# A change to a kernel

A Trainium2 kernel in raw Bass. Each change is traced through the code before it is run; then its result is given, and at the end why.

## The inputs

From the reference program:

~~~python
kernel_name = 'mk_xattn_ffn_d1_seqx_r4_d9d9d3'
~~~

The reference program's inputs, by name, type and shape:

~~~text
x: float32 [16, 256, 512]
ctx_2048: float32 [16, 256, 512]
L0_ffn_gate_up_packed: int32 [2816, 64]
L0_ffn_gate_up_scales: float16 [4, 2816]
L0_ffn_down_packed: int32 [512, 176]
L0_ffn_down_scales: float16 [11, 512]
~~~

## The kernel

This version passes the check below. Parts that the changes do not touch are left out, as marked.

~~~python
import concourse.bass as bass
from concourse import mybir
from contextlib import ExitStack
F32 = mybir.dt.float32
F32R = mybir.dt.float32r
F16 = mybir.dt.float16
F8 = mybir.dt.float8e4
U32 = mybir.dt.uint32
ALU = mybir.AluOpType
ACT = mybir.ActivationFunctionType
AXIS_X = mybir.AxisListType.X
P = 128
ROWS_PER_BATCH = 256
J = ROWS_PER_BATCH // P
RT = 2 * J
LN_EPS = 1e-5
RMS_EPS = 1e-6
WEIGHT_UNIT = 64.0
XN2_UNIT = 1024.0
def xattn_ffn_kernel(nc, x, ctx_in, gu_packed, gu_scales, dn_packed, dn_scales, out):
    B, S, D = x.shape
    I = dn_scales.shape[0] * P
    G = D // P
    T = I // P
    WG = P // 8
    MACROS = B // 2
    MACRO_ROWS = RT * P
    x_rows = x.rearrange("b s d -> (b s) d")
    ctx_rows = ctx_in.rearrange("b s d -> (b s) d")
    out_rows = out.rearrange("b s d -> (b s) d")
    GROUP_SUMS = T * 2 * G
    HALF_SUMS = GROUP_SUMS // 2
    GU_CHUNKS = [(0, 4), (4, 8), (8, 11)]
    DN_CHUNKS = [(0, 4), (4, 8), (8, 11)]
    CHUNK_WORDS = 2 * 4 * D // 8
    es = ExitStack()
    with es:
        def sb(name, shape, dt):
            return es.enter_context(nc.sbuf_tensor(name, shape, dt))
        def sem(name):
            return es.enter_context(nc.semaphore(name))
        gateupT = sb("gateupT", [P, G, 2, I], F16)
        with ExitStack() as scratch:
            def tmp(name, shape, dt):
                return scratch.enter_context(nc.sbuf_tensor(name, shape, dt))
            gu_words = tmp("gu_words", [P, 2 * T, D // 8], U32)
            gu_raised = tmp("gu_raised", [P, 2, CHUNK_WORDS], U32)
            gu_magnitudes = tmp("gu_magnitudes", [P, 2, 2, CHUNK_WORDS], U32)
            gu_codes = tmp("gu_codes", [P, 2 * T * (D // 8), 2], U32)
        down_hi = sb("down_hi", [P, T, D], F32R)
        down_lo = sb("down_lo", [P, T, D], F32R)
        gu_scale = sb("gu_scale", [P, G, 2, T], F32)
        dn_scale = sb("dn_scale", [P, G, T], F32)
        ident32 = sb("ident32", [P, P], F32)
        ident16 = sb("ident16", [P, P], F16)
        nibble_ident = sb("nibble_ident", [P, P], F16)
        minus_half = sb("minus_half", [P, RT], F32)
        x_sb = [sb(f"x_sb{b}", [P, J, D], F32) for b in range(2)]
        ctx_sb = [sb(f"ctx_sb{b}", [P, J, D], F32) for b in range(2)]
        xn_hi = sb("xn_hi", [P, J, D], F32R)
        xn_lo = sb("xn_lo", [P, J, D], F32R)
        ctx_hi = sb("ctx_hi", [P, J, D], F32R)
        ctx_lo = sb("ctx_lo", [P, J, D], F32R)
        work = sb("work", [P, 2, D], F32)
        exp_hi = sb("exp_hi", [P, G, D], F32R)
        exp_lo = sb("exp_lo", [P, G, D], F32R)
        ctxT_hi = sb("ctxT_hi", [P, G, ROWS_PER_BATCH], F32R)
# ... lines 68 to 81 left out
        sq_sum = sb("sq_sum", [P, RT], F32)
        mean_sq = sb("mean_sq", [P, RT], F32)
        inv_rms = sb("inv_rms", [P, RT], F32)
        with ExitStack() as scratch:
            def tmp(name, shape, dt):
                return scratch.enter_context(nc.sbuf_tensor(name, shape, dt))
            dn_words = tmp("dn_words", [P, G, I // 8], U32)
            dn_raised = tmp("dn_raised", [P, 2, CHUNK_WORDS], U32)
            dn_magnitudes = tmp("dn_magnitudes", [P, 2, 2, CHUNK_WORDS], U32)
            dn_codes = tmp("dn_codes", [P, G * (I // 8), 2], U32)
            diag = tmp("diag", [P, 2, G, 4, P], F16)
            gu_scale_rows = tmp("gu_scale_rows", [G * 2 * T, P], F16)
            gu_scale_mixed = tmp("gu_scale_mixed", [G * 2 * T, P], F16)
            dn_scale_rows = tmp("dn_scale_rows", [T, D], F16)
        part_a = sb("part_a", [P, 2, MACRO_ROWS], F32)
        part_b = sb("part_b", [P, 2, MACRO_ROWS], F32)
        gate_up = sb("gate_up", [P, 2, MACRO_ROWS], F32)
        tanh_g = sb("tanh_g", [P, MACRO_ROWS], F32)
        h = sb("h", [P, MACRO_ROWS], F32)
        HBUF = 2
        h_hi = sb("h_hi", [P, HBUF, MACRO_ROWS], F32R)
        h_lo = sb("h_lo", [P, HBUF, MACRO_ROWS], F32R)
        x2_cur = sb("x2_cur", [P, RT, D], F32)
        square = sb("square", [P, D], F16)
        def is_first(m):
            return isinstance(m, int) and m == 0
        psD = [es.enter_context(nc.psum_tensor(f"psD{i}", [P, D], F32)) for i in range(RT)]
        psG = [es.enter_context(nc.psum_tensor(f"psG{i}", [P, D], F32)) for i in range(3)]
        psA = es.enter_context(nc.psum_tensor("psA", [P, D], F32))
        SUM_USES = GROUP_SUMS + G - 1
        def bank(a, b, i):
            if is_first(a):
                return ([psA, psG[2]] if b == 0 else [psG[0], psG[1]])[i]
            return psA
        def sum_bank(m, t, n):
            return psG[(m * SUM_USES + t * 2 * G + n) % 3]
        def turn_bank(a, k):
            return psG[(a * SUM_USES - (G - 1) + k) % 3] if k < G - 1 else psA
        x_in = [sem(f"x_in{b}") for b in range(2)]
        ctx_loaded = [sem(f"ctx_loaded{b}") for b in range(2)]
        gu_words_in = sem("gu_words_in")
        dn_words_in = sem("dn_words_in")
        scales_in = sem("scales_in")
        x2_copied = sem("x2_copied")
        out_stored = sem("out_stored")
        ident_made = sem("ident_made")
        orders_mixed = sem("orders_mixed")
        scales_turned = sem("scales_turned")
        scales_ready = sem("scales_ready")
        bits_masked = sem("bits_masked")
        decoded = sem("decoded")
        weights_turned = sem("weights_turned")
        gu_copied = sem("gu_copied")
        down_hi_done = sem("down_hi_done")
        down_lo_done = sem("down_lo_done")
        diag_made = sem("diag_made")
        ln1_stats = sem("ln1_stats")
        ln1_aggr = sem("ln1_aggr")
        ln1_var = sem("ln1_var")
# ... lines 141 to 180 left out
        def later(count):
            return not isinstance(count, int) or count > 0
        def mixed(t):
            return t.rearrange("p (w b h) -> p w h b", b=4, h=2)
        def unmixed(t):
            return t.rearrange("p (w h b) -> p w h b", h=2, b=4)
        def words_of(c):
            if c < len(GU_CHUNKS):
                t0, t1 = GU_CHUNKS[c]
                return gu_words[:, :, :].rearrange("p (k t) w -> p k (t w)", k=2)[:, :, t0 * 64:t1 * 64]
            g0, g1 = DN_CHUNKS[c - len(GU_CHUNKS)]
            return dn_words[:, :, g0 * WG:g1 * WG]
        def codes_of(c, half):
            if c < len(GU_CHUNKS):
                t0, t1 = GU_CHUNKS[c]
                codes = gu_codes[:, :, :].rearrange("p (k n) h -> p k n h", k=2)
                return codes[:, :, t0 * 64:t1 * 64, half]
            g0, g1 = DN_CHUNKS[c - len(GU_CHUNKS)]
            codes = dn_codes[:, :, :].rearrange("p (o n) h -> p o n h", o=G)
            return codes[:, :, g0 * WG:g1 * WG, half]
        def raised_of(c):
            return (gu_raised if c < len(GU_CHUNKS) else dn_raised)[:, c % 2, :]
        def magnitudes_of(c, half):
            return (gu_magnitudes if c < len(GU_CHUNKS) else dn_magnitudes)[:, c % 2, half, :]
        def gu_group(k, t, g):
            at = (k * T + t) * (D // 8) + g * WG
            return gu_codes[:, at:at + WG, :].rearrange("p w h -> p (w h)").bitcast(F8)
        def dn_group(o, g):
            at = o * (I // 8) + g * WG
            return dn_codes[:, at:at + WG, :].rearrange("p w h -> p (w h)").bitcast(F8)
        def down_users(m, t):
            before = t - HBUF if t >= HBUF else max(u for u in range(T) if u % HBUF == t % HBUF) - T
            return m * (T * RT) + (before + 1) * RT
        @block.sync
        def _(sp):
            def load_x(a, b):
                sp.dma_start(x_sb[b][:, :, :],
                             x_rows[bass.ds(a * MACRO_ROWS + b * ROWS_PER_BATCH, ROWS_PER_BATCH), :]
                             .rearrange("(j p) d -> p j d", p=P)).then_inc(x_in[b], 16)
            def load_ctx(a, b):
                sp.dma_start(ctx_sb[b][:, :, :],
                             ctx_rows[bass.ds(a * MACRO_ROWS + b * ROWS_PER_BATCH, ROWS_PER_BATCH), :]
                             .rearrange("(j p) d -> p j d", p=P)).then_inc(ctx_loaded[b], 16)
            def store(m):
                sp.wait_ge(final_done, m * RT + RT)
                sp.dma_start(out_rows[bass.ds(m * MACRO_ROWS, MACRO_ROWS), :].rearrange("(r p) d -> p r d", p=P),
                             x2_cur[:, :, :]).then_inc(out_stored, 16)
            def copy_x2(m):
                if later(m * 16):
                    sp.wait_ge(out_stored, m * 16)
                sp.wait_ge(x2_done, m * RT + RT)
                sp.dma_start(x2_cur[:, :, :], x2_new[:, :, :]).then_inc(x2_copied, 16)
            def next_loads(a):
                for b in range(2):
                    sp.wait_ge(x2_done, a * RT + J * (b + 1))
                    load_x(a + 1, b)
                sp.wait_ge(xn2_turned, a * G + G)
                for b in range(2):
                    load_ctx(a + 1, b)
# ... lines 240 to 264 left out
        def _(pe):
            def three_passes(bank, stationary, moving, first, last):
                (s_hi, s_lo), (m_hi, m_lo) = stationary, moving
                nc.tensor.matmul(bank, s_hi, m_hi, start=first, stop=False)
                nc.tensor.matmul(bank, s_lo, m_hi, start=False, stop=False)
                return nc.tensor.matmul(bank, s_hi, m_lo, start=False, stop=last)
            def scores(a, b, e):
                q = a * 2 + b
                pe.wait_ge(xn_lo_done, q * J + J)
                pe.wait_ge(ctx_lo_done, q * J + J)
                if is_first(a):
                    if e >= 2:
                        pe.wait_ge(exp_done, q * G + e - 1)
                elif e > 0:
                    pe.wait_ge(exp_done, q * G + e)
                elif b == 0:
                    pe.wait_ge(xT_lo_done, a * G)
                else:
                    pe.wait_ge(x2_done, q * J)
                for j in range(J):
                    last = three_passes(bank(a, b, e % 2)[:, :],
                                        (ctx_hi[:, j, e * P:(e + 1) * P], ctx_lo[:, j, e * P:(e + 1) * P]),
                                        (xn_hi[:, j, :], xn_lo[:, j, :]), j == 0, j == J - 1)
                last.then_inc(scores_done, 1)
            def turn_ctx(a, b, pair):
                q = a * 2 + b
                if is_first(a):
                    pe.wait_ge(exp_done, q * G + 3 + pair)
                elif pair == 0:
                    pe.wait_ge(exp_done, q * G + G)
                else:
                    pe.wait_ge(ctxT_lo_done, q * G + 2)
                if is_first(a) and b == 0 and pair == 0:
                    pe.wait_ge(ident_made, 4)
                for k in range(2):
                    for j in range(J):
                        e = 2 * pair + k
                        last = nc.tensor.transpose(bank(a, b, pair)[:, (k * J + j) * P:(k * J + j + 1) * P],
                                                   ctx_sb[b][:, j, e * P:(e + 1) * P], ident32[:, :])
                last.then_inc(ctx_turned, 1)
            def mix(a, b, j, e):
                q = a * 2 + b
                if e == 0:
                    pe.wait_ge(ctxT_lo_done, q * G + G)
                    pe.wait_ge(exp_lo_done, q * G + G)
                    if j > 0 and not is_first(a):
                        pe.wait_ge(x2_done, q * J + j)
                last = three_passes(bank(a, b, j)[:, :],
                                    (ctxT_hi[:, e, j * P:(j + 1) * P], ctxT_lo[:, e, j * P:(j + 1) * P]),
                                    (exp_hi[:, e, :], exp_lo[:, e, :]), e == 0, e == G - 1)
                if e == G - 1:
                    last.then_inc(mix_done, 1)
            def turn_xn2(a):
                pe.wait_ge(xn2_done, a * RT + RT)
                for k in range(G):
# ... lines 320 to 324 left out
                    for rt in range(RT):
                        last = nc.tensor.transpose(turn_bank(a, k)[:, rt * P:(rt + 1) * P],
                                                   ctx_sb[rt // J][:, rt % J, k * P:(k + 1) * P], ident32[:, :])
                    last.then_inc(xn2_turned, 1)
            def group_sum(m, t, n):
                k, g = n // G, n % G
# ... lines 331 to 341 left out
                nc.tensor.matmul(sum_bank(m, t, n)[:, :], w, xT_hi[:, g, :], start=True, stop=False)
                nc.tensor.matmul(sum_bank(m, t, n)[:, :], w, xT_lo[:, g, :], start=False, stop=True).then_inc(group_sums, 1)
            def down(m, t, rt):
                if rt == 0:
                    pe.wait_ge(h_lo_done, m * T + t + 1)
                if t == 0:
                    if later(m * RT - RT + rt + 1):
                        pe.wait_ge(final_done, m * RT - RT + rt + 1)
                if is_first(m) and t == 0 and rt == 0:
                    pe.wait_ge(down_lo_done, T)
                cols = slice(rt * P, (rt + 1) * P)
                three_passes(psD[rt][:, :], (h_hi[:, t % HBUF, cols], h_lo[:, t % HBUF, cols]),
                             (down_hi[:, t, :], down_lo[:, t, :]), t == 0, t == T - 1).then_inc(down_done, 1)
            def turn_scales():
                pe.wait_ge(scales_in, 32)
                pe.wait_ge(orders_mixed, 2)
                nc.tensor.matmul(psD[0][:, 0:G * 2 * T], gu_scale_mixed[:, :], ident16[0:G * 2 * T, 0:G * 2 * T],
                                 start=True, stop=True).then_inc(scales_turned, 1)
                for o in range(G):
                    last = nc.tensor.matmul(psD[1][:, o * T:(o + 1) * T], dn_scale_rows[:, o * P:(o + 1) * P],
                                            ident16[0:T, 0:T], start=True, stop=True)
                last.then_inc(scales_turned, 1)
            def turn_weights(c):
                pe.wait_ge(decoded, 2 * c + 2)
                if c == 0:
                    pe.wait_ge(scales_ready, 2)
                if c < len(GU_CHUNKS):
                    t0, t1 = GU_CHUNKS[c]
                    for i in range(2 * (t1 - t0)):
                        use = 2 * t0 + i
                        k, t = i // (t1 - t0), t0 + i % (t1 - t0)
                        if later(use - RT + 1):
                            pe.wait_ge(gu_copied, use - RT + 1)
                        for g in range(G):
                            last = nc.tensor.matmul(psD[use % RT][:, g * P:(g + 1) * P], gu_group(k, t, g),
                                                    nibble_ident[:, :], start=True, stop=True)
                        last.then_inc(weights_turned, 1)
                else:
                    g0, g1 = DN_CHUNKS[c - len(GU_CHUNKS)]
                    pe.wait_ge(diag_made, c - len(GU_CHUNKS) + 1)
                    for g in range(g0, g1):
                        use = 2 * T + g
                        if use - RT < 2 * T:
                            pe.wait_ge(gu_copied, use - RT + 1)
                        else:
                            pe.wait_ge(down_lo_done, g - RT + 1)
                        for o in range(G):
                            last = nc.tensor.matmul(psD[use % RT][:, o * P:(o + 1) * P], dn_group(o, g),
                                                    diag[:, (c - len(GU_CHUNKS)) % 2, o, g - g0, :],
                                                    start=True, stop=True)
                        last.then_inc(weights_turned, 1)
            def ffn(m, attend):
                first = is_first(m)
# ... lines 395 to 578 left out
                group_sum(m, 10, 7)
                down(m, 8, 1)
                down(m, 8, 2)
                if attend:
                    turn_xn2(m + 1)
                down(m, 8, 3)
            turn_scales()
            scores(0, 0, 0)
            scores(0, 0, 1)
            scores(0, 0, 2)
            turn_weights(0)
            scores(0, 0, 3)
            turn_ctx(0, 0, 0)
            turn_ctx(0, 0, 1)
            turn_weights(1)
            mix(0, 0, 0, 0)
            mix(0, 0, 0, 1)
            mix(0, 0, 0, 2)
            mix(0, 0, 0, 3)
            mix(0, 0, 1, 0)
            mix(0, 0, 1, 1)
# ... lines 600 to 628 left out
        def _(dve):
            def layer_norm_stats(src, mean_var, stats, names, q):
                stats_sem, aggr_sem = names
                for j in range(J):
                    nc.vector.bn_stats(stats[:, j, :], src(j)).then_inc(stats_sem, 1)
                dve.wait_ge(stats_sem, q * J + J)
                for j in range(J):
                    nc.vector.bn_aggr(mean_var[:, j, :], stats[:, j, :]).then_inc(aggr_sem, 1)
            def ln1(a, b):
                dve.wait_ge(x_in[b], a * 16 + 16)
                layer_norm_stats(lambda j: x_sb[b][:, j, :], mv1[:, J * b:J * b + J, :],
                                 bn[:, 0, J * b:J * b + J, :], (ln1_stats, ln1_aggr), a * 2 + b)
            def normalise1(a, b, j):
                q = a * 2 + b
                dve.wait_ge(rstd1_done, q + 1)
                if later(q * G):
                    dve.wait_ge(exp_lo_done, q * G)
                nc.vector.tensor_scalar(work[:, j, :], x_sb[b][:, j, :], mv1[:, J * b + j, 0:1],
                                        rstd1[:, J * b + j:J * b + j + 1],
                                        ALU.subtract, ALU.mult).then_inc(xn_done, 1)
            def maximum(a, b, e):
                q = a * 2 + b
                dve.wait_ge(scores_done, q * G + e + 1)
                nc.vector.tensor_reduce(neg_max[:, e:e + 1], bank(a, b, e % 2)[:, :], AXIS_X, ALU.max,
                                        negate=True).then_inc(max_done, 1)
            def inverse_sums(a, b):
                q = a * 2 + b
                dve.wait_ge(exp_done, q * G + G)
                nc.vector.reciprocal(inv_sum[:, :], exp_sum[:, :]).then_inc(inv_sum_done, 1)
            def split_ctxT(a, b, pair):
                q = a * 2 + b
                dve.wait_ge(ctx_turned, q * 2 + pair + 1)
                if pair == 0:
                    dve.wait_ge(inv_sum_done, q + 1)
                    if later(q * J):
                        dve.wait_ge(mix_done, q * J)
                dve.wait_ge(ctxT_hi_done, q * G + 2 * pair + 2)
                for k in range(2):
                    e = 2 * pair + k
                    nc.vector.scalar_tensor_tensor(out=ctxT_lo[:, e, :], in0=bank(a, b, pair)[:, k * 256:(k + 1) * 256],
                                                   scalar=inv_sum[:, e:e + 1], in1=ctxT_hi[:, e, :].bitcast(F32),
                                                   op0=ALU.mult, op1=ALU.subtract).then_inc(ctxT_lo_done, 1)
            def residual(a, b, j):
                q = a * 2 + b
                dve.wait_ge(mix_done, q * J + j + 1)
                if later(a * 16):
                    dve.wait_ge(x2_copied, a * 16)
                nc.vector.tensor_tensor(x2_new[:, J * b + j, :], bank(a, b, j)[:, :], x_sb[b][:, j, :],
                                        ALU.add).then_inc(x2_done, 1)
            def ln2(a, b):
                q = a * 2 + b
                dve.wait_ge(x2_done, q * J + J)
                layer_norm_stats(lambda j: x2_new[:, J * b + j, :], mv2[:, J * b:J * b + J, :],
                                 bn[:, 1, J * b:J * b + J, :], (ln2_stats, ln2_aggr), q)
            def normalise2(a, b, j):
                q = a * 2 + b
                dve.wait_ge(rstd2_done, q + 1)
                rt = J * b + j
                nc.vector.tensor_scalar(unmixed(ctx_sb[b][:, j, :]), mixed(x2_new[:, rt, :]), mv2[:, rt, 0:1],
                                        rstd2[:, rt:rt + 1], ALU.subtract, ALU.mult).then_inc(xn2_done, 1)
            def split_xT(a):
                for k in range(G):
                    dve.wait_ge(xT_hi_done, a * G + k + 1)
                    nc.vector.tensor_tensor(xT_lo[:, k, :], turn_bank(a, k)[:, :], xT_hi[:, k, :],
                                            ALU.subtract).then_inc(xT_lo_done, 1)
            def scale_odd(m, t, n):
                k, g = n // G, n % G
                half = m * HALF_SUMS + (t * 8 + n) // 2
                dve.wait_ge(group_sums, m * GROUP_SUMS + t * 8 + n + 1)
                dve.wait_ge(even_scaled, half + 1)
                part = (part_a if g == 1 else part_b)[:, k, :]
                nc.vector.scalar_tensor_tensor(out=part, in0=sum_bank(m, t, n)[:, :], scalar=gu_scale[:, g, k, t:t + 1],
                                               in1=part, op0=ALU.mult, op1=ALU.add).then_inc(odd_scaled, 1)
            def silu(m, t):
                dve.wait_ge(tanh_done, m * T + t + 1)
                if later(m * T + t):
                    dve.wait_ge(h_lo_done, m * T + t)
                nc.vector.scalar_tensor_tensor(out=h[:, :], in0=tanh_g[:, :], scalar=1.0, in1=gate_up[:, 0, :],
                                               op0=ALU.add, op1=ALU.mult).then_inc(silu_done, 1)
            def times_up(m, t):
                dve.wait_ge(gate_up_done, m * (2 * T) + 2 * t + 2)
                dve.wait_ge(silu_done, m * T + t + 1)
                nc.vector.tensor_tensor(h[:, :], h[:, :], gate_up[:, 1, :], ALU.mult).then_inc(h_done, 1)
            def mean_squares(m):
                dve.wait_ge(squares_done, m * RT + RT)
                nc.vector.tensor_scalar(mean_sq[:, :], sq_sum[:, :], 1.0 / D, RMS_EPS, ALU.mult,
                                        ALU.add).then_inc(mean_sq_done, 1)
            def last_mean_square(rt):
                dve.wait_ge(squares_done, (MACROS - 1) * RT + rt + 1)
                nc.vector.tensor_scalar(mean_sq[:, rt:rt + 1], sq_sum[:, rt:rt + 1], 1.0 / D, RMS_EPS, ALU.mult,
                                        ALU.add).then_inc(mean_sq_done, 1)
            def finish(m, rt):
                last = isinstance(m, int) and m == MACROS - 1
                dve.wait_ge(inv_rms_done, m + 1 + (rt if last else 0))
                dve.wait_ge(x2_copied, m * 16 + 16)
                nc.vector.scalar_tensor_tensor(out=x2_cur[:, rt, :], in0=psD[rt][:, :], scalar=inv_rms[:, rt:rt + 1],
                                               in1=x2_cur[:, rt, :], op0=ALU.mult, op1=ALU.add).then_inc(final_done, 1)
            def mix_orders():
                dve.wait_ge(ident_made, 4)
                nc.vector.tensor_copy(unmixed(nibble_ident[:, :]), mixed(ident16[:, :])).then_inc(orders_mixed, 1)
                dve.wait_ge(scales_in, 32)
                nc.vector.tensor_copy(unmixed(gu_scale_mixed[:, :]), mixed(gu_scale_rows[:, :])).then_inc(orders_mixed, 1)
            def decode(c):
                dve.wait_ge(gu_words_in if c < len(GU_CHUNKS) else dn_words_in, 16)
                words = words_of(c)
                a, n = words.shape[1], words.shape[2]
                def view(t):
                    return t[:, 0:a * n].rearrange("p (a n) -> p a n", a=a)
                if later(2 * c - 2):
                    dve.wait_ge(decoded, 2 * c - 2)
                nc.vector.tensor_scalar(view(raised_of(c)), words, 4, None,
                                        ALU.logical_shift_left).then_inc(bits_masked, 1)
                nc.vector.tensor_scalar(view(magnitudes_of(c, 0)), words, 2, 0x1C1C1C1C,
                                        ALU.logical_shift_left, ALU.bitwise_and).then_inc(bits_masked, 1)
                nc.vector.tensor_scalar(view(magnitudes_of(c, 1)), words, 2, 0x1C1C1C1C,
                                        ALU.logical_shift_right, ALU.bitwise_and).then_inc(bits_masked, 1)
                dve.wait_ge(bits_masked, 3 * c + 2)
                nc.vector.scalar_tensor_tensor(out=codes_of(c, 0), in0=view(raised_of(c)), scalar=0x80808080,
                                               in1=view(magnitudes_of(c, 0)), op0=ALU.bitwise_and,
                                               op1=ALU.bitwise_or).then_inc(decoded, 1)
                dve.wait_ge(bits_masked, 3 * c + 3)
                nc.vector.scalar_tensor_tensor(out=codes_of(c, 1), in0=words, scalar=0x80808080,
                                               in1=view(magnitudes_of(c, 1)), op0=ALU.bitwise_and,
                                               op1=ALU.bitwise_or).then_inc(decoded, 1)
            def down_rest(c, k):
                g0, g1 = DN_CHUNKS[c]
                for g in range(g0 + 2 * k, min(g0 + 2 * k + 2, g1)):
                    use = 2 * T + g
                    dve.wait_ge(down_hi_done, g + 1)
                    nc.vector.scalar_tensor_tensor(out=down_lo[:, g, :], in0=psD[use % RT][:, :], scalar=WEIGHT_UNIT,
                                                   in1=down_hi[:, g, :].bitcast(F32), op0=ALU.mult,
                                                   op1=ALU.subtract).then_inc(down_lo_done, 1)
            def gate_up_scales():
                dve.wait_ge(scales_turned, 1)
                turned = psD[0][:, 0:G * 2 * T].rearrange("p (g k t) -> p g k t", g=G, k=2)
                for k in range(2):
                    last = nc.vector.tensor_scalar(gu_scale[:, :, k, :], turned[:, :, k, :], (0.5 if k else 1.0) / XN2_UNIT, None,
                                                   ALU.mult)
                last.then_inc(scales_ready, 1)
            def down_scales():
                dve.wait_ge(scales_turned, 2)
                nc.vector.tensor_copy(dn_scale[:, :, :].rearrange("p o g -> p (o g)"),
                                      psD[1][:, 0:G * T]).then_inc(scales_ready, 1)
            def ffn(m, attend):
                first = is_first(m)
                if not first:
                    times_up(m - 1, 10)
                scale_odd(m, 0, 1)
                scale_odd(m, 0, 3)
                if attend:
                    ln1(m + 1, 0)
                scale_odd(m, 0, 5)
                scale_odd(m, 0, 7)
# ... lines 782 to 904 left out
                silu(m, 10)
                if attend:
                    split_xT(m + 1)
            ln1(0, 0)
            normalise1(0, 0, 0)
            mix_orders()
            normalise1(0, 0, 1)
            ln1(0, 1)
            down_scales()
            decode(0)
            maximum(0, 0, 0)
            decode(1)
            gate_up_scales()
            maximum(0, 0, 1)
            decode(2)
            maximum(0, 0, 2)
            maximum(0, 0, 3)
            inverse_sums(0, 0)
            split_ctxT(0, 0, 0)
            split_ctxT(0, 0, 1)
            normalise1(0, 1, 0)
            normalise1(0, 1, 1)
            decode(3)
            decode(4)
            maximum(0, 1, 0)
            residual(0, 0, 0)
            maximum(0, 1, 1)
# ... lines 932 to 964 left out
        def _(act):
            def xn_high(a, b, j):
                q = a * 2 + b
                if later(q * G):
                    act.wait_ge(scores_done, q * G)
                act.wait_ge(xn_done, q * J + j + 1)
                nc.scalar.activation(xn_hi[:, j, :], work[:, j, :], ACT.Copy).then_inc(xn_hi_done, 1)
            def var_1(a, b):
                q = a * 2 + b
                act.wait_ge(ln1_aggr, q * J + J)
                nc.scalar.activation(var1[:, J * b:J * b + J], mv1[:, J * b:J * b + J, 1], ACT.Copy, bias=D * LN_EPS,
                                     scale=float(D)).then_inc(ln1_var, 1)
            def var_2(a, b):
                q = a * 2 + b
                act.wait_ge(ln2_aggr, q * J + J)
                nc.scalar.activation(var2[:, J * b:J * b + J], mv2[:, J * b:J * b + J, 1], ACT.Copy,
                                     bias=LN_EPS / XN2_UNIT ** 2, scale=XN2_UNIT ** -2).then_inc(ln2_var, 1)
            def ctx_high(a, b, j):
                q = a * 2 + b
                act.wait_ge(ctx_loaded[b], a * 16 + 16)
                if later(q * G):
                    act.wait_ge(scores_done, q * G)
                nc.scalar.activation(ctx_hi[:, j, :], ctx_sb[b][:, j, :], ACT.Copy).then_inc(ctx_hi_done, 1)
            def exponent(a, b, e):
                q = a * 2 + b
                act.wait_ge(max_done, q * G + e + 1)
                if later(q):
                    act.wait_ge(inv_sum_done, q)
                if e < 2:
                    act.wait_ge(xn_lo_done, q * J + J)
                else:
                    act.wait_ge(exp_lo_done, q * G + e - 1)
                nc.scalar.activation(work[:, e % 2, :], bank(a, b, e % 2)[:, :], ACT.Exp, bias=neg_max[:, e:e + 1],
                                     accum_out=exp_sum[:, e:e + 1]).then_inc(exp_done, 1)
                act.wait_ge(exp_done, q * G + e + 1)
                if later(q * J):
                    act.wait_ge(mix_done, q * J)
                nc.scalar.activation(exp_hi[:, e, :], work[:, e % 2, :], ACT.Copy).then_inc(exp_hi_done, 1)
            def ctxT_high(a, b, pair):
                q = a * 2 + b
                act.wait_ge(ctx_turned, q * 2 + pair + 1)
                if pair == 0:
                    act.wait_ge(inv_sum_done, q + 1)
                    if later(q * J):
                        act.wait_ge(mix_done, q * J)
                for k in range(2):
                    e = 2 * pair + k
                    nc.scalar.activation(ctxT_hi[:, e, :], bank(a, b, pair)[:, k * 256:(k + 1) * 256], ACT.Copy,
                                         scale=inv_sum[:, e:e + 1]).then_inc(ctxT_hi_done, 1)
            def xT_high(a):
                for k in range(G):
                    act.wait_ge(xn2_turned, a * G + k + 1)
                    nc.scalar.activation(xT_hi[:, k, :], turn_bank(a, k)[:, :], ACT.Copy).then_inc(xT_hi_done, 1)
            def scale_even(m, t, n):
                k, g = n // G, n % G
                act.wait_ge(group_sums, m * GROUP_SUMS + t * 8 + n + 1)
                if later(m * (2 * T) + 2 * t + k - 1):
                    act.wait_ge(gate_up_done, m * (2 * T) + 2 * t + k - 1)
                part = (part_a if g == 0 else part_b)[:, k, :]
                nc.scalar.activation(part, sum_bank(m, t, n)[:, :], ACT.Copy, scale=gu_scale[:, g, k, t:t + 1]).then_inc(even_scaled, 1)
            def tanh(m, t):
                act.wait_ge(gate_up_done, m * (2 * T) + 2 * t + 1)
                if later(m * T + t):
                    act.wait_ge(silu_done, m * T + t)
                nc.scalar.activation(tanh_g[:, :], gate_up[:, 0, :], ACT.Tanh, scale=0.5).then_inc(tanh_done, 1)
            def h_high(m, t):
                act.wait_ge(h_done, m * T + t + 1)
                if later(down_users(m, t)):
                    act.wait_ge(down_done, down_users(m, t))
                nc.scalar.activation(h_hi[:, t % HBUF, :], h[:, :], ACT.Copy).then_inc(h_hi_done, 1)
            def squares(m, rt):
                act.wait_ge(down_done, m * (T * RT) + (T - 1) * RT + rt + 1)
                act.wait_ge(mean_sq_done, m)
                act.wait_ge(squares_done, m * RT + rt)
                nc.scalar.activation(square[:, :], psD[rt][:, :], ACT.Square,
                                     accum_out=sq_sum[:, rt:rt + 1]).then_inc(squares_done, 1)
            def copy_weights(c, k):
                if c < len(GU_CHUNKS):
                    t0, t1 = GU_CHUNKS[c]
                    for t in range(t0, t1):
                        use = 2 * t0 + k * (t1 - t0) + t - t0
                        act.wait_ge(weights_turned, use + 1)
                        nc.scalar.activation(gateupT[:, :, k, t * P:(t + 1) * P],
                                             psD[use % RT][:, :].rearrange("p (g o) -> p g o", g=G),
                                             ACT.Copy, scale=WEIGHT_UNIT).then_inc(gu_copied, 1)
                else:
                    g0, g1 = DN_CHUNKS[c - len(GU_CHUNKS)]
                    for g in range(g0 + 2 * k, min(g0 + 2 * k + 2, g1)):
                        use = 2 * T + g
                        act.wait_ge(weights_turned, use + 1)
                        nc.scalar.activation(down_hi[:, g, :], psD[use % RT][:, :], ACT.Copy,
                                             scale=WEIGHT_UNIT).then_inc(down_hi_done, 1)
            def ffn(m, attend):
                first = is_first(m)
                scale_even(m, 0, 0)
                if not first:
                    h_high(m - 1, 10)
                scale_even(m, 0, 2)
                if attend:
                    ctx_high(m + 1, 0, 0)
                scale_even(m, 0, 4)
# ... lines 1066 to 1227 left out
        def _(pool):
            def rstd_1(a, b):
                q = a * 2 + b
                pool.wait_ge(ln1_var, q + 1)
                nc.gpsimd.tensor_tensor(rstd1[:, J * b:J * b + J], var1[:, J * b:J * b + J], minus_half[:, 0:J],
                                        ALU.pow).then_inc(rstd1_done, 1)
            def rstd_2(a, b):
                q = a * 2 + b
                pool.wait_ge(ln2_var, q + 1)
                nc.gpsimd.tensor_tensor(rstd2[:, J * b:J * b + J], var2[:, J * b:J * b + J], minus_half[:, 0:J],
                                        ALU.pow).then_inc(rstd2_done, 1)
            def xn_low(a, b, j):
                q = a * 2 + b
                pool.wait_ge(xn_hi_done, q * J + j + 1)
                nc.gpsimd.tensor_tensor(xn_lo[:, j, :], work[:, j, :], xn_hi[:, j, :].bitcast(F32),
                                        ALU.subtract).then_inc(xn_lo_done, 1)
            def ctx_low(a, b, j):
                q = a * 2 + b
                pool.wait_ge(ctx_hi_done, q * J + j + 1)
                nc.gpsimd.tensor_tensor(ctx_lo[:, j, :], ctx_sb[b][:, j, :], ctx_hi[:, j, :].bitcast(F32),
                                        ALU.subtract).then_inc(ctx_lo_done, 1)
            def exp_low(a, b, e):
                q = a * 2 + b
                pool.wait_ge(exp_hi_done, q * G + e + 1)
                nc.gpsimd.tensor_tensor(exp_lo[:, e, :], work[:, e % 2, :], exp_hi[:, e, :].bitcast(F32),
                                        ALU.subtract).then_inc(exp_lo_done, 1)
            def add_parts(m, t, k):
                pool.wait_ge(odd_scaled, m * HALF_SUMS + t * G + 2 * k + 2)
                if k == 0:
                    if later(m * T + t):
                        pool.wait_ge(silu_done, m * T + t)
                else:
                    if later(m * T + t):
                        pool.wait_ge(h_done, m * T + t)
                nc.gpsimd.tensor_tensor(gate_up[:, k, :], part_a[:, k, :], part_b[:, k, :],
                                        ALU.add).then_inc(gate_up_done, 1)
            def h_low(m, t):
                pool.wait_ge(h_hi_done, m * T + t + 1)
                nc.gpsimd.tensor_tensor(h_lo[:, t % HBUF, :], h[:, :], h_hi[:, t % HBUF, :].bitcast(F32),
                                        ALU.subtract).then_inc(h_lo_done, 1)
            def inverse_rms(m):
                pool.wait_ge(mean_sq_done, m + 1)
                nc.gpsimd.tensor_tensor(inv_rms[:, :], mean_sq[:, :], minus_half[:, :], ALU.pow).then_inc(inv_rms_done, 1)
            def last_inverse_rms(rt):
                pool.wait_ge(mean_sq_done, MACROS + rt)
                nc.gpsimd.tensor_tensor(inv_rms[:, rt:rt + 1], mean_sq[:, rt:rt + 1], minus_half[:, rt:rt + 1],
                                        ALU.pow).then_inc(inv_rms_done, 1)
            def diagonals(c):
                g0, g1 = DN_CHUNKS[c]
                pool.wait_ge(scales_ready, 2)
                if c >= 2:
                    pool.wait_ge(weights_turned, 2 * T + DN_CHUNKS[c - 2][1])
                for o in range(G):
                    last = nc.gpsimd.tensor_tensor(
                        diag[:, c % 2, o, 0:g1 - g0, :], ident16[:, :].unsqueeze(1).broadcast_to([P, g1 - g0, P]),
                        dn_scale[:, o, g0:g1].unsqueeze(2).broadcast_to([P, g1 - g0, P]), ALU.mult)
                last.then_inc(diag_made, 1)
            def ffn(m, attend):
                first = is_first(m)
# ... lines 1287 to 1355 left out
                    rstd_2(m + 1, 1)
                add_parts(m, 10, 1)
            for ident in (ident32, ident16):
                made = 0 if ident is ident32 else 2
                nc.gpsimd.memset(ident[:, :], 0.0).then_inc(ident_made, 1)
                pool.wait_ge(ident_made, made + 1)
                nc.gpsimd.affine_select(out=ident[:, :], in_=ident[:, :], compare_op=ALU.not_equal, fill=1.0, base=0,
                                        pattern=[[-1, P]], channel_multiplier=1).then_inc(ident_made, 1)
            nc.gpsimd.memset(minus_half[:, :], -0.5).then_inc(ident_made, 1)
            pool.wait_ge(ident_made, 5)
            ctx_low(0, 0, 0)
            rstd_1(0, 0)
            ctx_low(0, 0, 1)
            xn_low(0, 0, 0)
            xn_low(0, 0, 1)
            exp_low(0, 0, 0)
            exp_low(0, 0, 1)
            diagonals(0)
            rstd_1(0, 1)
# ... lines 1375 to 1395 left out
_INS = ['x', 'ctx_2048', 'L0_ffn_gate_up_packed', 'L0_ffn_gate_up_scales', 'L0_ffn_down_packed', 'L0_ffn_down_scales']
_OUTS = [((16, 256, 512), 'float32')]
def kernel(**inputs):
# ... lines 1399 to 1404 left out
    for name in _INS:
# ... lines 1406 to 1409 left out
        args.append(nc.dram_tensor(f"in_{name}_dram", a.shape, _mybir.dt.from_np(a.dtype), kind="ExternalInput").ap())
    for i, (shape, dtype) in enumerate(_OUTS):
        dt = _mybir.dt.from_np(_np.dtype(dtype))
        args.append(nc.dram_tensor(f"out_{i}_dram", shape, dt, kind="ExternalOutput").ap())
# ... lines 1414 to 1418 left out
~~~

## The check

Each version is built for the chip and then run in the instruction-level simulator with its race detector on. The run must end, and the outputs must be finite and agree with the reference within bounds. A version can fail by a data race, a semaphore race, a deadlock, NaN or inf, wrong values, a read of memory that it has not written, or a refusal by the build. The simulator fills memory that was never written with NaN and refuses most reads of bytes that still belong to an earlier tile.

## Change 1, to the kernel above

~~~diff
--- before.py
+++ after.py
@@ -17,6 +17,10 @@
 RMS_EPS = 1e-6
 WEIGHT_UNIT = 64.0
 XN2_UNIT = 1024.0
+H_UNIT = 1024.0
+DOWN_TOP = 2048.0
+LEAST_SCALE = 2.0 ** -24
+EXPONENT_BITS = 0x7F800000
 def xattn_ffn_kernel(nc, x, ctx_in, gu_packed, gu_scales, dn_packed, dn_scales, out):
     B, S, D = x.shape
     I = dn_scales.shape[0] * P
@@ -47,14 +51,26 @@
             gu_raised = tmp("gu_raised", [P, 2, CHUNK_WORDS], U32)
             gu_magnitudes = tmp("gu_magnitudes", [P, 2, 2, CHUNK_WORDS], U32)
             gu_codes = tmp("gu_codes", [P, 2 * T * (D // 8), 2], U32)
-        down_hi = sb("down_hi", [P, T, D], F32R)
-        down_lo = sb("down_lo", [P, T, D], F32R)
+        down_hi = sb("down_hi", [P, T, D], F16)
+        down_lo = sb("down_lo", [P, T, D], F16)
         gu_scale = sb("gu_scale", [P, G, 2, T], F32)
         dn_scale = sb("dn_scale", [P, G, T], F32)
         ident32 = sb("ident32", [P, P], F32)
         ident16 = sb("ident16", [P, P], F16)
         nibble_ident = sb("nibble_ident", [P, P], F16)
         minus_half = sb("minus_half", [P, RT], F32)
+        ones_row = sb("ones_row", [1, P], F32)
+        gu_powers = sb("gu_powers", [P, G * 2 * T], U32)
+        dn_powers = sb("dn_powers", [P, G * T], U32)
+        gu_range = sb("gu_range", [P, 2, T], F32)
+        h_range = sb("h_range", [P, T], F32)
+        inv_range = sb("inv_range", [P, T], F32)
+        peaks = sb("peaks", [P, 2], F32)
+        top = sb("top", [1, 2], F32)
+        inv_top = sb("inv_top", [1, 1], F32)
+        down_unit = sb("down_unit", [P, 1], F32)
+        down_weight_unit = sb("down_weight_unit", [P, T], F32)
+        rms_eps = sb("rms_eps", [P, 1], F32)
         x_sb = [sb(f"x_sb{b}", [P, J, D], F32) for b in range(2)]
         ctx_sb = [sb(f"ctx_sb{b}", [P, J, D], F32) for b in range(2)]
         xn_hi = sb("xn_hi", [P, J, D], F32R)
@@ -99,8 +115,8 @@
         tanh_g = sb("tanh_g", [P, MACRO_ROWS], F32)
         h = sb("h", [P, MACRO_ROWS], F32)
         HBUF = 2
-        h_hi = sb("h_hi", [P, HBUF, MACRO_ROWS], F32R)
-        h_lo = sb("h_lo", [P, HBUF, MACRO_ROWS], F32R)
+        h_hi = sb("h_hi", [P, HBUF, MACRO_ROWS], F16)
+        h_lo = sb("h_lo", [P, HBUF, MACRO_ROWS], F16)
         x2_cur = sb("x2_cur", [P, RT, D], F32)
         square = sb("square", [P, D], F16)
         def is_first(m):
@@ -128,6 +144,10 @@
         orders_mixed = sem("orders_mixed")
         scales_turned = sem("scales_turned")
         scales_ready = sem("scales_ready")
+        range_steps = sem("range_steps")
+        dn_peak_done = sem("dn_peak_done")
+        peaks_turned = sem("peaks_turned")
+        unit_spread = sem("unit_spread")
         bits_masked = sem("bits_masked")
         decoded = sem("decoded")
         weights_turned = sem("weights_turned")
@@ -273,6 +293,10 @@
                 pe.wait_ge(xn_lo_done, q * J + J)
                 pe.wait_ge(ctx_lo_done, q * J + J)
                 if is_first(a):
+                    if b == 1 and e == 0:
+                        pe.wait_ge(range_steps, 7)
+                    if b == 1 and e == 1:
+                        pe.wait_ge(range_steps, 11)
                     if e >= 2:
                         pe.wait_ge(exp_done, q * G + e - 1)
                 elif e > 0:
@@ -361,6 +385,18 @@
                     last = nc.tensor.matmul(psD[1][:, o * T:(o + 1) * T], dn_scale_rows[:, o * P:(o + 1) * P],
                                             ident16[0:T, 0:T], start=True, stop=True)
                 last.then_inc(scales_turned, 1)
+            def turn_peaks():
+                pe.wait_ge(range_steps, 6)
+                pe.wait_ge(dn_peak_done, 2)
+                pe.wait_ge(ident_made, 4)
+                nc.tensor.matmul(psG[0][0:1, 0:P], peaks[:, 0:1], ident32[:, :], start=True, stop=True)
+                nc.tensor.matmul(psG[0][0:1, P:2 * P], peaks[:, 1:2], ident32[:, :], start=True,
+                                 stop=True).then_inc(peaks_turned, 1)
+            def spread_unit():
+                pe.wait_ge(range_steps, 10)
+                pe.wait_ge(ident_made, 6)
+                nc.tensor.matmul(psG[1][:, 0:1], ones_row[:, :], inv_top[:, :], start=True,
+                                 stop=True).then_inc(unit_spread, 1)
             def turn_weights(c):
                 pe.wait_ge(decoded, 2 * c + 2)
                 if c == 0:
@@ -585,8 +621,10 @@
             turn_scales()
             scores(0, 0, 0)
             scores(0, 0, 1)
+            turn_peaks()
             scores(0, 0, 2)
             turn_weights(0)
+            spread_unit()
             scores(0, 0, 3)
             turn_ctx(0, 0, 0)
             turn_ctx(0, 0, 1)
@@ -711,11 +749,11 @@
                 nc.vector.tensor_tensor(h[:, :], h[:, :], gate_up[:, 1, :], ALU.mult).then_inc(h_done, 1)
             def mean_squares(m):
                 dve.wait_ge(squares_done, m * RT + RT)
-                nc.vector.tensor_scalar(mean_sq[:, :], sq_sum[:, :], 1.0 / D, RMS_EPS, ALU.mult,
+                nc.vector.tensor_scalar(mean_sq[:, :], sq_sum[:, :], 1.0 / D, rms_eps[:, 0:1], ALU.mult,
                                         ALU.add).then_inc(mean_sq_done, 1)
             def last_mean_square(rt):
                 dve.wait_ge(squares_done, (MACROS - 1) * RT + rt + 1)
-                nc.vector.tensor_scalar(mean_sq[:, rt:rt + 1], sq_sum[:, rt:rt + 1], 1.0 / D, RMS_EPS, ALU.mult,
+                nc.vector.tensor_scalar(mean_sq[:, rt:rt + 1], sq_sum[:, rt:rt + 1], 1.0 / D, rms_eps[:, 0:1], ALU.mult,
                                         ALU.add).then_inc(mean_sq_done, 1)
             def finish(m, rt):
                 last = isinstance(m, int) and m == MACROS - 1
@@ -755,20 +793,62 @@
                 for g in range(g0 + 2 * k, min(g0 + 2 * k + 2, g1)):
                     use = 2 * T + g
                     dve.wait_ge(down_hi_done, g + 1)
-                    nc.vector.scalar_tensor_tensor(out=down_lo[:, g, :], in0=psD[use % RT][:, :], scalar=WEIGHT_UNIT,
-                                                   in1=down_hi[:, g, :].bitcast(F32), op0=ALU.mult,
+                    nc.vector.scalar_tensor_tensor(out=down_lo[:, g, :], in0=psD[use % RT][:, :],
+                                                   scalar=down_weight_unit[:, g:g + 1],
+                                                   in1=down_hi[:, g, :], op0=ALU.mult,
                                                    op1=ALU.subtract).then_inc(down_lo_done, 1)
+            def gate_up_ranges():
+                dve.wait_ge(scales_turned, 1)
+                nc.vector.tensor_scalar(gu_powers[:, :], psD[0][:, 0:G * 2 * T].bitcast(U32), EXPONENT_BITS, None,
+                                        ALU.bitwise_and).then_inc(range_steps, 1)
+                dve.wait_ge(range_steps, 1)
+                nc.vector.tensor_reduce(gu_range[:, :, :],
+                                        gu_powers[:, :].bitcast(F32).rearrange("p (g k t) -> p k t g", g=G, k=2), AXIS_X,
+                                        ALU.max).then_inc(range_steps, 1)
+                dve.wait_ge(range_steps, 2)
+                nc.vector.tensor_scalar(gu_range[:, :, :], gu_range[:, :, :], LEAST_SCALE, None,
+                                        ALU.max).then_inc(range_steps, 1)
+                dve.wait_ge(range_steps, 3)
+                nc.vector.tensor_tensor(h_range[:, :], gu_range[:, 0, :], gu_range[:, 1, :],
+                                        ALU.mult).then_inc(range_steps, 1)
+                dve.wait_ge(range_steps, 4)
+                nc.vector.reciprocal(inv_range[:, :], h_range[:, :]).then_inc(range_steps, 1)
+                nc.vector.tensor_reduce(peaks[:, 0:1], h_range[:, :], AXIS_X, ALU.max).then_inc(range_steps, 1)
             def gate_up_scales():
-                dve.wait_ge(scales_turned, 1)
+                dve.wait_ge(range_steps, 5)
                 turned = psD[0][:, 0:G * 2 * T].rearrange("p (g k t) -> p g k t", g=G, k=2)
-                for k in range(2):
-                    last = nc.vector.tensor_scalar(gu_scale[:, :, k, :], turned[:, :, k, :], (0.5 if k else 1.0) / XN2_UNIT, None,
-                                                   ALU.mult)
-                last.then_inc(scales_ready, 1)
+                nc.vector.tensor_scalar(gu_scale[:, :, 0, :], turned[:, :, 0, :], 1.0 / XN2_UNIT, None, ALU.mult)
+                nc.vector.scalar_tensor_tensor(out=gu_scale[:, :, 1, :], in0=turned[:, :, 1, :],
+                                               scalar=0.5 / (XN2_UNIT * H_UNIT),
+                                               in1=inv_range[:, :].unsqueeze(1).broadcast_to([P, G, T]),
+                                               op0=ALU.mult, op1=ALU.mult).then_inc(scales_ready, 1)
             def down_scales():
                 dve.wait_ge(scales_turned, 2)
+                nc.vector.tensor_scalar(dn_powers[:, :], psD[1][:, 0:G * T].bitcast(U32), EXPONENT_BITS, None,
+                                        ALU.bitwise_and).then_inc(dn_peak_done, 1)
                 nc.vector.tensor_copy(dn_scale[:, :, :].rearrange("p o g -> p (o g)"),
                                       psD[1][:, 0:G * T]).then_inc(scales_ready, 1)
+                dve.wait_ge(dn_peak_done, 1)
+                nc.vector.tensor_reduce(peaks[:, 1:2], dn_powers[:, :].bitcast(F32), AXIS_X,
+                                        ALU.max).then_inc(dn_peak_done, 1)
+            def common_unit():
+                dve.wait_ge(peaks_turned, 1)
+                nc.vector.tensor_reduce(top[:, :], psG[0][0:1, 0:2 * P].rearrange("p (k n) -> p k n", k=2), AXIS_X,
+                                        ALU.max).then_inc(range_steps, 1)
+                dve.wait_ge(range_steps, 7)
+                nc.vector.tensor_scalar(top[:, :], top[:, :], LEAST_SCALE ** 2, None, ALU.max).then_inc(range_steps, 1)
+                dve.wait_ge(range_steps, 8)
+                nc.vector.tensor_tensor(inv_top[:, :], top[:, 0:1], top[:, 1:2], ALU.mult).then_inc(range_steps, 1)
+                dve.wait_ge(range_steps, 9)
+                nc.vector.reciprocal(inv_top[:, :], inv_top[:, :]).then_inc(range_steps, 1)
+            def down_units():
+                dve.wait_ge(unit_spread, 1)
+                nc.vector.tensor_scalar(down_unit[:, :], psG[1][:, 0:1], DOWN_TOP, None, ALU.mult).then_inc(range_steps, 1)
+                dve.wait_ge(range_steps, 11)
+                nc.vector.tensor_scalar(down_weight_unit[:, :], h_range[:, :], down_unit[:, 0:1], WEIGHT_UNIT, ALU.mult,
+                                        ALU.mult).then_inc(range_steps, 1)
+                nc.vector.tensor_scalar(rms_eps[:, :], down_unit[:, :], down_unit[:, 0:1], RMS_EPS / H_UNIT ** 2,
+                                        ALU.mult, ALU.mult).then_inc(range_steps, 1)
             def ffn(m, attend):
                 first = is_first(m)
                 if not first:
@@ -911,14 +991,17 @@
             normalise1(0, 0, 1)
             ln1(0, 1)
             down_scales()
+            gate_up_ranges()
+            gate_up_scales()
             decode(0)
             maximum(0, 0, 0)
             decode(1)
-            gate_up_scales()
             maximum(0, 0, 1)
+            common_unit()
             decode(2)
             maximum(0, 0, 2)
             maximum(0, 0, 3)
+            down_units()
             inverse_sums(0, 0)
             split_ctxT(0, 0, 0)
             split_ctxT(0, 0, 1)
@@ -1049,11 +1132,13 @@
                                              ACT.Copy, scale=WEIGHT_UNIT).then_inc(gu_copied, 1)
                 else:
                     g0, g1 = DN_CHUNKS[c - len(GU_CHUNKS)]
+                    if g0 == 0 and k == 0:
+                        act.wait_ge(range_steps, 12)
                     for g in range(g0 + 2 * k, min(g0 + 2 * k + 2, g1)):
                         use = 2 * T + g
                         act.wait_ge(weights_turned, use + 1)
                         nc.scalar.activation(down_hi[:, g, :], psD[use % RT][:, :], ACT.Copy,
-                                             scale=WEIGHT_UNIT).then_inc(down_hi_done, 1)
+                                             scale=down_weight_unit[:, g:g + 1]).then_inc(down_hi_done, 1)
             def ffn(m, attend):
                 first = is_first(m)
                 scale_even(m, 0, 0)
@@ -1263,7 +1348,7 @@
                                         ALU.add).then_inc(gate_up_done, 1)
             def h_low(m, t):
                 pool.wait_ge(h_hi_done, m * T + t + 1)
-                nc.gpsimd.tensor_tensor(h_lo[:, t % HBUF, :], h[:, :], h_hi[:, t % HBUF, :].bitcast(F32),
+                nc.gpsimd.tensor_tensor(h_lo[:, t % HBUF, :], h[:, :], h_hi[:, t % HBUF, :],
                                         ALU.subtract).then_inc(h_lo_done, 1)
             def inverse_rms(m):
                 pool.wait_ge(mean_sq_done, m + 1)
@@ -1362,6 +1447,7 @@
                 nc.gpsimd.affine_select(out=ident[:, :], in_=ident[:, :], compare_op=ALU.not_equal, fill=1.0, base=0,
                                         pattern=[[-1, P]], channel_multiplier=1).then_inc(ident_made, 1)
             nc.gpsimd.memset(minus_half[:, :], -0.5).then_inc(ident_made, 1)
+            nc.gpsimd.memset(ones_row[:, :], 1.0).then_inc(ident_made, 1)
             pool.wait_ge(ident_made, 5)
             ctx_low(0, 0, 0)
             rstd_1(0, 0)
~~~

### Trace

1. Hunks in order.
 - Constants: `H_UNIT`, `DOWN_TOP`, `LEAST_SCALE`, `EXPONENT_BITS`.
 - SBUF: `down_hi`, `down_lo` go from F32R to F16; twelve small tensors from `ones_row` to `rms_eps` are added after `minus_half`.
 - `h_hi`, `h_lo` go to F16.
 - Four semaphores: `range_steps`, `dn_peak_done`, `peaks_turned`, `unit_spread`.
 - `scores`: two waits for a=0, b=1.
 - PE: `turn_peaks` (psG[0]) and `spread_unit` (psG[1]), with their calls.
 - DVE: `rms_eps` operand; `down_rest` scalar; `gate_up_ranges`, `gate_up_scales`, `down_scales`, `common_unit`, `down_units`, and the calls.
 - ACT: wait for `range_steps` 12 and a pointer scale in `copy_weights`.
 - Pool: `h_low` loses a bitcast; a memset of `ones_row` takes `ident_made` to 6.

2. SBUF placement first. `gateupT` is followed by a `with ExitStack() as scratch` that holds `gu_words`, `gu_raised`, `gu_magnitudes`, `gu_codes`; the stack closes, and `down_hi` is allocated next. The closed context gives its bytes back, so later tensors lie over the scratch. Bytes per partition, with D=512, G=4, T=11, CHUNK_WORDS=512, offsets from the end of `gateupT`:
 - `gu_words` 22·64·4 = 5632: 0 to 5632.
 - `gu_raised` 2·512·4 = 4096: to 9728.
 - `gu_magnitudes` 8192: to 17920.
 - `gu_codes` 22·64·2·4 = 11264: 17920 to 29184.

3. Question: what lies over 0 to 29184? Before the change `down_hi` and `down_lo` took 11·512·4 = 22528 each, 45056 together, so only those two covered the scratch, and both are written late. After it each takes 11264, together 22528. The tensors after them now start at 22528, inside `gu_codes`:
 - `gu_scale` 352: 22528 to 22880; `dn_scale` 176: to 23056.
 - `ident32` 512: to 23568; `ident16` 256: to 23824; `nibble_ident` 256: to 24080.
 - `minus_half` 16: to 24096; `ones_row` 512: to 24608; the powers and ranges: to about 25384.
 - `x_sb0` 4096: to about 29480.

 Alignment padding could shift these by some bytes. The shortfall is 6656 bytes, so the overlap remains.

4. Which instruction writes there? `decode(0)` has chunk (0, 4); `codes_of` takes `codes[:, :, t0 * 64:t1 * 64, half]` for both k. One t is 512 bytes. For k=0, t=0..3 the bytes are 17920 to 19968, inside `down_lo`. For k=1 the base is 17920 + 5632 = 23552, so t=0..3 is 23552 to 25600. That covers the end of `ident32`, all of `ident16`, `nibble_ident`, `minus_half`, `ones_row`, the powers and the ranges; `decode(1)`, chunk (4, 8), goes on from 25600 into `x_sb0`. `decode(2)`, chunk (8, 11), reaches k=0, t=9..10 at 22528 to 23552: `gu_scale`, `dn_scale` and most of `ident32`.

5. Is each of those accesses ordered against the decode?
 - Pool's `rstd_1(0, 1)` reads `minus_half[:, 0:J]` after `pool.wait_ge(ln1_var, q + 1)`, value 2. DVE issues `ln1(0, 1)`, `down_scales`, `gate_up_ranges` and `gate_up_scales`, then `decode(0)`. The waits there name `x_in[1]`, `ln1_stats`, `scales_turned`, `dn_peak_done`, `range_steps`, `gu_words_in`, `bits_masked`; none names `rstd1_done` 2. Nothing orders the Pool read against the DVE write of those bytes.
 - Pool's `diagonals(0)` reads `ident16` after `pool.wait_ge(scales_ready, 2)`, which `gate_up_scales` gives just before `decode(0)`. The decode does not wait for `diag_made`. This pair is unordered too.
 - Memsets: `rstd_1(0, 0)` comes after them on Pool and `normalise1` waits for `rstd1_done`, so those are ordered. The `turn_scales` read of `ident16` is ordered by `scales_turned` 2.

 Two cross-engine pairs stay open. The Trainium skill's big-picture page says that engines run in parallel and synchronise only through semaphores.

6. Even a lucky order gives damaged data. `nibble_ident` is overwritten by codes before `turn_weights(0)`, which waits for `decoded` 2, reads it as the permutation. Residual reads the clobbered head of `x_sb0`.

7. The second scratch is 2816 + 4096 + 8192 + 5632 + 8192 + 256 + 256 + 1024 = 30464 bytes. With `h_hi` and `h_lo` at 2048 each, `x2_cur` moves from offset 24576 to 20480 and now covers `diag` slot 0 (20736 to 24832), which DN chunk 2 still uses. Whether `copy_x2(0)` can run before that depends on PE and SP call lists that are partly left out, so this is set aside.

8. PSUM. `turn_peaks` writes psG[0], which `bank` does not use until `scores(0,1,0)`; that now waits for `range_steps` 7, the `top` reduction that reads it. psG[1] has the same cover: `range_steps` 11 is its reader. `turn_weights(0)` waits for `scales_ready` 2, after all reads of psD[0] and psD[1]. The second matmul into psG[0] clears bits only, as the PSUM page says, so columns 0 to 127 keep their data.

9. Deadlock? DVE `common_unit` needs `peaks_turned`; PE issues `turn_peaks` after `scores(0,0,1)`, which has no wait on exp. `turn_peaks` needs `range_steps` 6 and `dn_peak_done` 2, both issued earlier on DVE. `spread_unit` needs `range_steps` 10 from `common_unit`, and `ident_made` 6. `down_units` follows `maximum(0, 0, 3)`, and PE issues `spread_unit` before `scores(0, 0, 3)`. The printed chain has no cycle.

10. Values. The partition order of `h_range` matches `down_hi` through `gu_scale_mixed`, and weights stay below 6·2·2048 = 24576. `psD` grows to the order of 1e6, however, and `square` is still F16, so `ACT.Square` writes values above 65504 there. The accumulator sums fp32 results, as the activation-table page says, so `sq_sum` stays finite; but an inf on the way is likely. It comes at the end of a macro, far after `decode(0)`.

11. Weighing. The halved down tensors no longer cover the gate/up scratch, so the decoded words land on identities, `minus_half` and `x_sb0`. The Pool reads against the DVE decode are unordered on every schedule and come in the prologue, before wrong values reach an output and before the F16 overflow. The forecast is a data race in SBUF, with inf and wrong values as the alternatives.

Verdict before the run: it fails with a data race (chance of passing: 3 in 100).

### Result

The version read memory that it had not written, or went out of bounds.

~~~text
RuntimeError: Attempt to read data for sbuf tensor peaks (id: 25) accessed memory that's potentially conflicting with
  - gu_codes (line 49, 
~~~

## Trying a fix

Steps 3 and 4 found it: `peaks` lies near offset 25312, inside `gu_codes`. The message is cut after line 49. `gu_codes` needs bytes of its own. Step 7's `x2_cur` is moved off `diag` as a precaution, and step 10's narrow `square` is widened too.

~~~diff
--- before.py
+++ after.py
@@ -45,4 +45,5 @@
             return es.enter_context(nc.semaphore(name))
         gateupT = sb("gateupT", [P, G, 2, I], F16)
+        gu_codes = sb("gu_codes", [P, 2 * T * (D // 8), 2], U32)
         with ExitStack() as scratch:
             def tmp(name, shape, dt):
@@ -51,5 +52,4 @@
             gu_raised = tmp("gu_raised", [P, 2, CHUNK_WORDS], U32)
             gu_magnitudes = tmp("gu_magnitudes", [P, 2, 2, CHUNK_WORDS], U32)
-            gu_codes = tmp("gu_codes", [P, 2 * T * (D // 8), 2], U32)
         down_hi = sb("down_hi", [P, T, D], F16)
         down_lo = sb("down_lo", [P, T, D], F16)
@@ -99,4 +99,5 @@
         mean_sq = sb("mean_sq", [P, RT], F32)
         inv_rms = sb("inv_rms", [P, RT], F32)
+        x2_cur = sb("x2_cur", [P, RT, D], F32)
         with ExitStack() as scratch:
             def tmp(name, shape, dt):
@@ -118,6 +119,5 @@
         h_hi = sb("h_hi", [P, HBUF, MACRO_ROWS], F16)
         h_lo = sb("h_lo", [P, HBUF, MACRO_ROWS], F16)
-        x2_cur = sb("x2_cur", [P, RT, D], F32)
-        square = sb("square", [P, D], F16)
+        square = sb("square", [P, D], F32)
         def is_first(m):
             return isinstance(m, int) and m == 0
~~~

The remaining first scratch is 17920 bytes, under the 22528 of `down_hi` and `down_lo`, which are written late. `x2_cur` leaves the second scratch. `square` at 20480 to 22528 there covers code and `diag` bytes, but is written only after `down_done`. The reservations add 11264 and 8192 bytes against 26624 freed, so space is likely enough. The new scaling's accuracy and the left-out call lists remain the risk. Chance of passing: 82 in 100.

The patched version passed the check.

The run confirms that separate bytes for `gu_codes` remove the refused read; the patched version was not run on a chip. The patch cures the fault and keeps the change, giving up reuse of 11264 bytes for `gu_codes` and of 8192 for `x2_cur`. "`gu_codes` needs bytes of its own" is too strong: a tensor of at least 6656 bytes after `down_lo`, first written after the last read of `gu_codes`, would also do. Moving `x2_cur` and widening `square` were not tested alone, so neither is shown to be needed.

## Why change 1 failed

The deciding rule comes from the check's text: most reads of bytes that still belong to an earlier tile are refused. As F32R, `down_hi` and `down_lo` took 45056 bytes and covered the whole scratch of 29184, which protected these lines before the change. A chip would be harmed: by the code, `nibble_ident` is overwritten before `turn_weights(0)`, which waits for `decoded` 2 (not run).

The trace in hindsight. Steps 2 to 4 found the overlap. Step 5 went wrong: "Nothing orders the Pool read against the DVE write". Pool issues `exp_low(0, 0, 0)` before `diagonals(0)` and `rstd_1(0, 1)`. That waits for `exp_hi_done` 1, hence `max_done` 1, which `maximum(0, 0, 0)` gives after `decode(0)` on the DVE. So both Pool reads come after the overwrite, as reads of stolen bytes, not as the claimed races. "Unordered on every schedule" in step 11 falls with it.

No step set `turn_peaks` against the decode, though step 4 had the ranges inside 23552 to 25600. That pair is unordered by the printed waits: `turn_peaks` waits for nothing that follows `decode(0)`, and `decode(0)` does not wait for `peaks_turned`. So a race on `peaks` does exist in the code, but the failure that the result reports is the refused read, under the check's printed rule on an earlier tile's bytes.

Step 7's worry about `diag` slot 0 stays open: the patched version takes `x2_cur` out of the second scratch, so its run does not test the old placement. The patched version's run does not settle step 10's "an inf on the way is likely" either, since it makes `square` F32.

To carry over. When a change shrinks tensors allocated right after a closed scratch scope, total the bytes that still cover the scratch; then, for each tensor now lying over it, settle by the waits that no scratch write can fall between the tensor's write and its last read, and that no write of the tensor can reach scratch bytes that are still to be read. A conflicting pair of these accesses by two compute instructions that neither a wait nor an explicit drain orders is a fault too.
